# A change to a kernel

A Trainium2 kernel in raw Bass. Each change is traced through the code before it is run; then its result is given, and at the end why.

## The inputs

The reference program's inputs, by name, type and shape:

~~~text
x: float32 [3125, 64]
src: int32 [103125]
dst: int32 [103125]
edge_attr_16: float32 [103125, 16]
edge_attr_64: float32 [103125, 64]
edge_attr_9: float32 [103125, 9]
L0_gnn_W_in: float32 [64, 128]
L0_gnn_b_in: float32 [128]
L0_gnn_eW1: float32 [4, 256, 64]
L0_gnn_eb1: float32 [4, 64]
L0_gnn_eW2: float32 [4, 64, 64]
L0_gnn_eb2: float32 [4, 64]
L0_gnn_nW1: float32 [4, 192, 128]
L0_gnn_nb1: float32 [4, 128]
L0_gnn_nW2: float32 [4, 128, 128]
L0_gnn_nb2: float32 [4, 128]
L0_gnn_W_out: float32 [128, 64]
L0_gnn_b_out: float32 [64]
L1_gnn_Wq: float32 [64, 128]
L1_gnn_Cqk: float32 [64, 9, 128]
L1_gnn_Cv: float32 [64, 9, 128]
L1_gnn_k_w1: float32 [64, 64]
L1_gnn_k_b1: float32 [64]
L1_gnn_k_w2: float32 [64, 128]
L1_gnn_k_b2: float32 [128]
L1_gnn_v_w1: float32 [64, 64]
L1_gnn_v_b1: float32 [64]
L1_gnn_v_w2: float32 [64, 128]
L1_gnn_v_b2: float32 [128]
L1_gnn_W_out: float32 [128, 64]
L1_gnn_W_self: float32 [64, 64]
L1_gnn_gamma: float32 [64]
L1_gnn_beta: float32 [64]
L2_gnn_W1: float32 [144, 64]
L2_gnn_b1: float32 [64]
L2_gnn_W2: float32 [64, 64]
L2_gnn_b2: float32 [64]
L2_gnn_W3: float32 [128, 64]
L2_gnn_b3: float32 [64]
~~~

## The kernel

This version passes the check below. Parts that the changes do not touch are left out, as marked.

~~~python
from contextlib import ExitStack
import concourse.bass as bass
from concourse import mybir
ALU = mybir.AluOpType
ACT = mybir.ActivationFunctionType
AX = mybir.AxisListType
F32 = mybir.dt.float32
BF16 = mybir.dt.bfloat16
I32 = mybir.dt.int32
P = 128
N = 3125
NE = 103125
NB = -(-N // P)
NPAD = NB * P
W = 8
EC = -(-NE // P)
# ... lines 17 to 23 left out
GT = 4
GE = GT * P
PER = {"s": 1, "d": 1}
TILES = {o: groups(PER[o]) * PER[o] for o in "sd"}
G = TILES["d"] // GT
D = 64
HID = 128
LAYERS = 4
AHEAD = 4
CH = 5
CHN = CH * P
HALF = CHN // 2
NCH = NB // CH
BIG = 1.0e30
NOKEY = 255
A, S = 16, 9
H, HD = 8, 16
# ... lines 41 to 43 left out
FD = F_NODE + 1
WD = OKV + FD
CHUNK = -(-TILES["d"] // (2 * (LAYERS - 1) * GT)) * GT
# ... lines 47 to 50 left out
EC8 = -(-EC // W) * W
KQ = 16
# ... lines 53 to 58 stand in the diff
        self.n = 0
    def at(self, ins, by=1):
        self.n += by
        ins.then_inc(self.sem, by)
class Turn:
    def __init__(self, n, unroll, t, j, fixed):
        self.n, self.u, self.t, self.j, self.fixed = n, unroll, t, j, fixed
    def live(self, s):
        return not self.fixed or 0 <= self.t - s < self.n
    def has(self, s, lag):
        return not self.fixed or self.t - s - lag >= 0
    def i(self, s):
        return self.t - s if self.fixed else self.t * self.u + (self.j - s)
    def buf(self, s, n=2):
        return (self.j - s) % n
    def uses(self, s, n=2):
        return (self.t - s) // n + 1 if self.fixed else self.t * (self.u // n) + (self.j - s) // n + 1
def turns(eng, n, depth, lead, body, unroll=2):
# ... lines 77 to 89 left out
def build(nc, x_in, src_in, dst_in, ea16, ea64, ea9, L0_W_in, L0_b_in, L0_eW1, L0_eb1, L0_eW2, L0_eb2, L0_nW1,
# ... lines 91 to 93 left out
    with ExitStack() as ctx:
        signals = {}
        def sig(name):
            if name not in signals:
                signals[name] = Signal(nc, ctx, name)
            return signals[name]
        def sb(name, shape, dt=F32):
            return ctx.enter_context(nc.sbuf_tensor(name, shape, dt))
        def dram(name, shape, dt=F32):
            return nc.dram_tensor(name, shape, dt, kind="Internal").ap()
        PS = ctx.enter_context(nc.psum_tensor("psum", [P, 8 * 512], F32))
        bank = [PS[:, b * 512:(b + 1) * 512] for b in range(8)]
        pe, dve, act, pool, sp = nc.tensor, nc.vector, nc.scalar, nc.gpsimd, nc.sync
        done = sig("dve_step")
        loaded = sig("loaded")
        def join():
            nc.all_engine_barrier()
        def meet():
            nc.multi_engine_barrier([mybir.EngineType.PE, mybir.EngineType.DVE, mybir.EngineType.Activation, mybir.EngineType.SP])
        def step(ins):
            done.at(ins)
            dve.wait_ge(done.sem, done.n)
# ... lines 116 to 121 left out
        ident = sb("ident", [P, P])
        lane = sb("lane", [P, 1])
        node_iota = sb("node_iota", [P, P])
        ones = sb("ones", [P, P])
        before = sb("before", [P, P])
# ... lines 127 to 130 left out
        shT = dram("shT", [S, TILES["d"] * P])
        nodeT = dram("nodeT", [1 + TILES["d"] * P])
# ... lines 133 to 138 stand in the diff
            iota_done.at(pool.iota(lane[:], [[0, 1]], base=0, channel_multiplier=1, allow_small_or_imprecise_dtypes=True))
# ... lines 140 to 151 left out
        def split_bias(row3, parts3, work):
            hi, mid, low, left = work
# ... lines 154 to 160 left out
        slots, keyrow, gidx, key, blk = {}, {}, {}, {}, {}
# ... lines 162 to 167 left out
        xn = sb("xn", [P, NB, D])
        xT = sb("xT", [D, NPAD])
        xc = sb("xc", [P, CH * D])
        xr = dram("xr", [NPAD, D])
        sq = sb("sq", [P, NB, D])
# ... lines 173 to 176 left out
        ptab = sb("ptab", [P, NB * D])
# ... lines 178 to 194 left out
        def tmp(name, shape, dt=F32):
            return pre.enter_context(nc.sbuf_tensor(name, shape, dt))
# ... lines 197 to 212 stand in the diff
        pattern = tmp("pattern", [P, WD])
        tile_ends = tmp("tile_ends", [1, NB], I32)
        table = tmp("table", [P, TILES["s"], 2])
# ... lines 216 to 218 left out
        cnt = tmp("cnt", [P, NB])
        first = tmp("first", [P, NB])
        itot = tmp("itot", [P, NB], I32)
        ngr = tmp("ngr", [P, NB])
        gend = tmp("gend", [P, NB])
        hit = tmp("hit", [P, 7, NB])
# ... lines 225 to 230 stand in the diff
        kvw2 = tmp("kvw2", [P, OKV])
        kvb2r = tmp("kvb2r", [3, OKV])
        kvb2 = tmp("kvb2", [3, OKV], BF16)
        kvb2w = split_work("kvb2w", OKV, tmp)
        hi8, lo8, node8, pos8 = bucket8, pos8, onesw8, rank8
# ... lines 236 to 238 left out
        def ts(name, shape, dt=F32):
            return sorting.enter_context(nc.sbuf_tensor(name, shape, dt))
# ... lines 241 to 451 left out
            def turn(k):
                if k.live(0):
                    if k.has(0, 2):
                        dve.wait_ge(counted.sem, counted.n + k.i(0) - 1)
                    digits_of(k, 0)
# ... lines 457 to 461 left out
            def turn(k):
                if k.live(0):
                    i, j = k.i(0), k.buf(0)
                    pe.wait_ge(digits.sem, digits.n + i + 1)
                    pe.nop(nofuse=True)
                    for t in range(W):
                        ins = pe.matmul(bank[3][:, 0:NB], oh_lo[j][:, t, :], oh_hi[j][:, t, :], start=False, stop=True, skip_group_check=True)
                    ins.then_inc(counted.sem, 1)
# ... lines 470 to 479 left out
            def turn(k):
                if k.live(0):
                    i, j = k.i(0), k.buf(0)
                    if k.has(0, 2):
                        sp.wait_ge(turned_lo.sem, turned_lo.n + i - 1)
                        sp.nop(nofuse=True)
                    sp.dma_start(lo_bc[j][:], lorow[bass.ds(i * (W * P), W * P)].partition_broadcast(P)).then_inc(lo_in[j].sem, 16)
                    if k.has(0, 2):
                        sp.wait_ge(tie_set.sem, tie_set.n + i - 1)
                        sp.nop(nofuse=True)
                    sp.dma_start(node_bc[j][:], noderow[bass.ds(i * (W * P), W * P)].partition_broadcast(P)).then_inc(node_in[j].sem, 16)
# ... lines 491 to 518 left out
            def turn(k):
                if k.live(1):
                    i, j = k.i(1), k.buf(1)
                    act.wait_ge(prefixed.sem, prefixed.n + i + 1)
                    if k.has(1, 2):
                        act.wait_ge(gathered.sem, gathered.n + i - 1)
                    act.copy(snap[j][:], bank[4][:, 0:(W + 1) * NB]).then_inc(snapped.sem, 1)
# ... lines 526 to 791 left out
        def features_sp(g):
# ... lines 793 to 797 left out
            for to, in_ in ((sh_in[j], ea9), (attr_in[j], ea16)):
                for p0, p1 in WHOLE:
                    feats_in[j].at(sp.dma_start(to[p0:p1, :, :].rearrange("p c f -> p (c f)"),
                                                in_[p0 * EC:p1 * EC, :].rearrange("(p c) f -> p c f", c=EC)[:, c0:c0 + FC, :].rearrange("p c f -> p (c f)")), 16)
                if tail > 0:
# ... lines 803 to 808 stand in the diff
            for j in range(2):
# ... lines 810 to 816 left out
        def keys_pe(o, at):
            pe.wait_ge(done.sem, at)
# ... lines 819 to 840 left out
        def factor_pe():
            pe.wait_ge(done.sem, biases_split)
            pe.wait_ge(weights_in.sem, weights_in.n)
# ... lines 844 to 849 stand in the diff
                    pe.wait_ge(e_relu.sem, e_relu.n + i + 1)
# ... lines 851 to 874 left out
        def factor_act():
# ... lines 876 to 878 left out
            def turn(k):
# ... lines 880 to 892 left out
                if k.live(5):
                    i, j = k.i(5), k.buf(5, AHEAD)
                    lo = 2 + 4 * k.buf(5)
# ... lines 896 to 929 left out
        keys_dve("s", keyt)
# ... lines 931 to 938 stand in the diff
            e_loaded[j].n += 16 * sum(loads[j::AHEAD])
# ... lines 940 to 945 left out
        def net_buffers(of):
            stack = ctx.enter_context(ExitStack())
            def nb(name, shape, dt=F32):
                return stack.enter_context(nc.sbuf_tensor(f"{name}_{of}", shape, dt))
# ... lines 950 to 952 left out
        net, gi, gx, msg, h1, pre_s, aggT, ohs = net_buffers("l0")
        chunks = ctx.enter_context(ExitStack())
        chunk = [chunks.enter_context(nc.sbuf_tensor(f"chunk{j}", [P, CHUNK, FD], F32)) for j in range(2)]
        turnedc = [chunks.enter_context(nc.sbuf_tensor(f"turnedc{j}", [GT * FD, CHUNK // GT * P], F32)) for j in range(2)]
        qst_b = chunks.enter_context(nc.sbuf_tensor("qst_b", [P, CH, D], F32))
        def edge_messages(o, local, feature=None, opening={}):
# ... lines 959 to 961 left out
            gi_set, oht_set, oh_set, local_done, pre_done, pre_turned, silu1, second, silu2, summed, added = (sig(x) for x in names)
            keys_in = [sig(f"keys_in{j}") for j in range(2)]
            rows_in = [sig(f"rows_in{j}") for j in range(AHEAD)]
# ... lines 965 to 984 left out
                def turn(k):
                    if k.live(0):
                        i, j = k.i(0), k.buf(0, AHEAD)
                        pool.wait_ge(gi_set.sem, gi_set.n + i + 1)
                        if k.has(0, AHEAD):
                            pool.wait_ge(pre_done.sem, pre_done.n + i - (AHEAD - 1))
                        pool.nop(nofuse=True)
                        for c_ in range(W):
                            pool.indirect_dma_start(gx[j][:, c_, :], None, xr, bass.IndirectOffsetOnAxis(ap=gi[j][:, c_:c_ + 1], axis=0)).then_inc(rows_in[j].sem, 16)
                turns(pool, n, depth, lead, turn, AHEAD)
            def messages_pe():
                def turn(k):
# ... lines 997 to 1023 left out
                    if k.live(4):
# ... lines 1025 to 1030 left out
                        for q in range(GT):
                            ins = pe.matmul(bank[2][:, q * P:(q + 1) * P], h1[:, q * P:(q + 1) * P], w2[:], start=False, stop=True,
                                            skip_group_check=True)
# ... lines 1034 to 1046 left out
            def messages_act():
                def turn(k):
# ... lines 1049 to 1056 left out
                    if feature and k.live(3):
# ... lines 1058 to 1061 left out
                        act.copy(feT[:], bank[4][0:4 * FD, 0:2 * P]).then_inc(fe_kept.sem, 1)
                    if k.live(4):
                        i, j = k.i(4), k.buf(4)
                        act.wait_ge(second.sem, second.n + i + 1)
                        if k.has(4, 2):
                            act.wait_ge(summed.sem, summed.n + i - 1)
                        act.activation(msg[j][:], bank[2][:, :], ACT.Silu).then_inc(silu2.sem, 1)
# ... lines 1069 to 1074 stand in the diff
                            dve.wait_ge(rows_in[j].sem, rows_in[j].n + (k.uses(0, AHEAD) - 1) * (16 * W))
                        dve.tensor_copy(gi[j][:], gidx[o][:, bass.ds(i * W, W)]).then_inc(gi_set.sem, 1)
                    if k.live(3):
                        i, j = k.i(3), k.buf(3)
                        dve.wait_ge(keys_in[j].sem, keys_in[j].n + k.uses(3) * 16)
                        if k.has(3, 1):
                            dve.wait_ge(local_done.sem, local_done.n + i)
                        dve.tensor_scalar(oht[:], kr[j][:], lane[:, 0:1], None, ALU.is_equal).then_inc(oht_set.sem, 1)
                    if k.live(5):
                        i, j = k.i(5), k.buf(5)
                        if k.has(5, 2):
                            dve.wait_ge(summed.sem, summed.n + i - 1)
# ... lines 1087 to 1137 left out
        def blocks_of(eng, o, i, tiles=W):
            ng = tiles // PER[o]
            return nc.values_load_multi_w_load_instructions(
                blk[o][0:1, bass.ds(i * ng, ng)], engines=[eng.engine], min_val=0, max_val=NB - 1,
                skip_runtime_bounds_check_because="each counts those of the NB - 1 inner block ends that lie at or before its group")[1]
# ... lines 1143 to 1344 left out
        def features_out_sp(l):
            sp.wait_ge(chunk_kept.sem, chunk_kept.n)
            sp.nop(nofuse=True)
            for h in range(2):
                t0, w = chunk_part(l, h)
                to = shT[:, t0 * P:(t0 + w) * P].rearrange("s (g t e) -> s t g e", t=GT, e=P)
                rows_out.at(sp.dma_start(slot_rows[:, t0 * FD:(t0 + w) * FD], chunk[h][:, 0:w, :].rearrange("p t r -> p (t r)")), 16)
                to_n = nodeT[1 + t0 * P:1 + (t0 + w) * P].rearrange("(a g t e) -> a t g e", a=1, t=GT, e=P)
                for t in range(GT):
                    features_out.at(sp.dma_start(to_n[:, t, :, :], turnedc[h][t * FD + F_NODE:t * FD + F_NODE + 1, 0:w // GT * P].rearrange("s (g e) -> s g e", e=P)), 16)
                    features_out.at(sp.dma_start(to[:, t, :, :], turnedc[h][t * FD + F_SH:t * FD + F_SH + S, 0:w // GT * P].rearrange("s (g e) -> s g e", e=P)), 16)
# ... lines 1356 to 1361 stand in the diff
            layer(l)
# ... lines 1363 to 1366 left out
        def t1(name, shape, dt=F32):
            return ctx1.enter_context(nc.sbuf_tensor(name, shape, dt))
# ... lines 1369 to 1399 left out
        def weights2_sp():
# ... lines 1401 to 1405 left out
            for k in range(2):
                loaded.at(sp.dma_start(w2[k * D:(k + 1) * D, k * D:(k + 1) * D], L2_W2), 16)
            loaded.at(sp.dma_start(b2r[:], L2_b2.partition_broadcast(3)), 16)
# ... lines 1409 to 1420 stand in the diff
        sp.wait_ge(loaded.sem, loaded.n)
        sp.wait_ge(features_out.sem, features_out.n)
        sp.wait_ge(rows_out.sem, rows_out.n)
        sp.nop(nofuse=True)
# ... lines 1425 to 1506 left out
        depth1, lead1 = 4, 7
# ... lines 1508 to 1510 left out
        def logits_sp():
            def turn(k):
                if k.live(0):
                    i, j = k.i(0), k.buf(0)
                    upto(sp, "oht1_set", k, 0, 2)
                    sp.nop(nofuse=True)
                    sp.dma_start(kr[j][:, 0:GE], keyrow["d"][bass.ds(i * GE, GE)].partition_broadcast(P)).then_inc(keys_in1[j].sem, 16)
                    upto(sp, "xa_set", k, 0, 2)
                    sp.nop(nofuse=True)
                    for s_ in range(S - 1):
                        sp.dma_start(shb[j][s_ % 2 * D:(s_ % 2 + 1) * D, s_ // 2, :],
                                     shT[s_:s_ + 1, bass.ds(i * GE, GE)].rearrange("a n -> (a n)").partition_broadcast(D)).then_inc(feat_in1[j].sem, 16)
            turns(sp, G, depth1, lead1, turn, AHEAD)
        def logits_pool():
            def turn(k):
                if k.live(0):
                    i, j, r = k.i(0), k.buf(0), k.buf(0, AHEAD)
                    upto(pool, "gi1_set", k, 0)
                    upto(pool, "turned1", k, 0, AHEAD)
                    upto(pool, "gx_read", k, 0, AHEAD)
# ... lines 1531 to 1537 stand in the diff
                    j, p = k.buf(3), t // 2
# ... lines 1539 to 1666 left out
        for j in range(2):
            keys_in1[j].n += 16 * (G // 2)
            wrows_in[j].n += 16 * (G // 2)
            feat_in1[j].n += 16 * (S - 1) * (G // 2)
# ... lines 1671 to 1677 stand in the diff
            return loop3.enter_context(nc.sbuf_tensor(name, shape, dt))
# ... lines 1679 to 1760 left out
        def exp_act():
            act.wait_ge(less_set.sem, less_set.n + MQ // 4)
            for c in range(4):
                part_ = attall[:, c * TILES["d"] * H // 4:(c + 1) * TILES["d"] * H // 4]
# ... lines 1765 to 1784 left out
        exp_act()
# ... lines 1786 to 1792 stand in the diff
        dve.memset(acc_odd[:], 0.0)
        loop2 = ExitStack()
        def t3(name, shape, dt=F32):
            return loop2.enter_context(nc.sbuf_tensor(name, shape, dt))
        v_in = [t3(f"v_in{j}", [P, W, H * HD]) for j in range(AHEAD)]
        msg1 = [t3(f"amsg{j}", [P, W, AW]) for j in range(2)]
# ... lines 1799 to 1805 stand in the diff
        acc_set = sig("part_added")
# ... lines 1807 to 1811 left out
        def sums_sp():
            def turn(k):
                if k.live(0):
                    i, r = k.i(0), k.buf(0, AHEAD)
                    upto(sp, "msg_set", k, 0, AHEAD)
                    sp.nop(nofuse=True)
                    sp.dma_start(v_in[r][:].rearrange("p t f -> p (t f)"), vtab[:, bass.ds(i * (W * H * HD), W * H * HD)]).then_inc(v_here[r].sem, 16)
            turns(sp, G2, depth2, lead2, turn, AHEAD)
        def sums_pe():
            def turn(k):
                if k.live(2):
                    i, j = k.i(2), k.buf(2)
                    upto(pe, "oh1_set", k, 2)
                    upto(pe, "msg_set", k, 2)
                    upto(pe, "exs", k, 2)
                    if k.has(2, 2):
                        pe.wait_ge(acc_set.sem, acc_set.n + (i - 1) * W)
                    pe.nop(nofuse=True)
                    for t in range(W):
                        ins = pe.matmul(psum_of(j, t), ohs2[j][:, t, :], msg1[j][:, t, :], start=True, stop=True)
                    ins.then_inc(s1["summed1"].sem, 1)
            turns(pe, G2, depth2, lead2, turn, AHEAD)
        def sums_act():
            def turn(k):
                if k.live(1):
                    i, j = k.i(1), k.buf(1)
                    upto(act, "summed1", k, 1, 2)
                    act.nop(nofuse=True)
                    act.copy(msg1[j][:, :, 0:H * (HD + 1)].rearrange("p t (h d) -> p t h d", h=H)[:, :, :, HD],
                             attall[:, bass.ds(i * (W * H), W * H)].rearrange("p (t h) -> p t h", h=H)).then_inc(s1["exs"].sem, 1)
# ... lines 1842 to 1872 left out
            s1[x].n += G2
# ... lines 1874 to 1880 stand in the diff
        upd, updT = hcur, z1T
# ... lines 1882 to 1919 left out
        def update1_act():
            for i in range(NCH):
# ... lines 1922 to 1924 left out
                act.copy(updT[:], PS[:, 0:CHN]).then_inc(evicted.sem, 1)
        update1_dve()
        update1_pe()
# ... lines 1928 to 1934 stand in the diff
        by_f = "p b f -> p f b"
        all_summed = sig("all_summed")
        step(dve.tensor_reduce(part[:], att_o[:].rearrange(by_f), AX.X, ALU.add))
        pe.wait_ge(done.sem, done.n)
# ... lines 1939 to 1945 left out
        pe.wait_ge(done.sem, done.n)
# ... lines 1947 to 1959 left out
        net, gi, gx, msg, h1, pre_s, aggT, ohs = net_buffers("l2")
        fe = [sb(f"fe{j}", [P, W * FD]) for j in range(2)]
        feT = sb("feT", [4 * FD, 2 * P])
# ... lines 1963 to 1974 stand in the diff
            sd_done.at(act.activation(dinv[:], dinv[:], ACT.Sqrt))
# ... lines 1976 to 1978 left out
        def gather_p_features(i):
            bl = blocks_of(pe, "d", i)
            for c_ in range(2):
                for half in range(2):
                    at = (2 * c_ + half) * P
                    pe.matmul(bank[0][:, at:at + P], feT[:, c_ * P:(c_ + 1) * P], w1e[half],
                              start=at == 0, stop=True, skip_group_check=True)
            for t in range(W):
# ... lines 1987 to 1993 stand in the diff
            def bias(i):
                dve.wait_ge(product.sem, product.n + i + 1)
                dve.tensor_tensor(qs[i % 2][:], bank[i % 2][:, 0:CH * D].rearrange("p (b f) -> p b f", f=D),
                                  b3[:].unsqueeze(1).broadcast_to([P, CH, D]), ALU.add).then_inc(biased.sem, 1)
# ... lines 1998 to 2021 left out
        update2_act()
# ... lines 2023 to 2106 stand in the diff
        result.at(sp.dma_start(out[(NB - 1) * P:N, :], xn[0:N - (NB - 1) * P, NB - 1, :]), 16)
        sp.wait_ge(result.sem, result.n)
        sp.nop(nofuse=True)
# ... lines 2110 to 2130 left out
~~~

## The check

Each version is built for the chip and then run in the instruction-level simulator with its race detector on. The run must end, and the outputs must be finite and agree with the reference within bounds. A version can fail by a data race, a semaphore race, a deadlock, NaN or inf, wrong values, a read of memory that it has not written, or a refusal by the build. The simulator fills memory that was never written with NaN and refuses most reads of bytes that still belong to an earlier tile.

## Change 1, to the kernel above

~~~diff
--- before.py
+++ after.py
@@ -53,6 +53,15 @@
 MQ = TILES["d"] // KQ
 LQ = MQ * P
 assert MQ * KQ == TILES["d"] and KQ * H == P
+TW = TILES["s"]
+PT = (NE + NB * NB * (P - 1)) // P
+PT = -(-PT // W) * W
+NG16 = TW // (2 * W)
+EMPTY = float(NOKEY * P + P - 1)
+COUNT_AT, RANK_AT = 46, 120
+LAG = 10
+SIDE = 2
+assert NG16 * 2 * W == TW
 class Signal:
     def __init__(self, nc, ctx, name):
         self.sem = ctx.enter_context(nc.semaphore("s_" + name))
@@ -133,6 +142,9 @@
         lorow = dram("lorow", [EC8 * P], BF16)
         noderow = dram("noderow", [EC8 * P])
         xr2 = dram("xr2", [NPAD, XW])
+        pair_slots = dram("pair_slots", [PT * P, 1])
+        pair_blk = dram("pair_blk", [PT])
+        pair_row = sb("pair_row", [P, TW], I32)
         iota_done = sig("iota")
         def constants_pool():
             iota_done.at(pool.iota(node_iota[:], [[1, P]], base=0, channel_multiplier=0, allow_small_or_imprecise_dtypes=True))
@@ -197,16 +209,18 @@
         NG = EC // FC
         src = tmp("src", [P, EC], I32)
         dst = tmp("dst", [P, EC], I32)
-        bucket8 = tmp("bucket", [P, EC8])
+        bucket8 = tmp("bucket", [P, TW])
         bucket = bucket8[:, 0:EC]
-        member = tmp("member", [P, EC])
-        onesw8 = tmp("onesw", [P, EC8])
+        member_w = tmp("member", [P, TW])
+        member = member_w[:, 0:EC]
+        onesw8 = tmp("onesw", [P, TW])
         onesw = onesw8[:, 0:EC]
-        rank8 = tmp("rank", [P, EC8])
+        rank8 = tmp("rank", [P, TW])
         rank = rank8[:, 0:EC]
-        pos8 = tmp("pos", [P, EC8])
+        pos8 = tmp("pos", [P, TW])
         pos = pos8[:, 0:EC]
-        ibuf = tmp("ibuf", [P, EC], I32)
+        ibuf_w = tmp("ibuf", [P, TW], I32)
+        ibuf = ibuf_w[:, 0:EC]
         row = {o: tmp(f"row_{o}", [P, EC], I32) for o in "sd"}
         rec_s = tmp("rec_s", [P, EC, 2])
         low_d = tmp("low_d", [P, EC], I32)
@@ -225,6 +239,8 @@
         gb = tmp("gb", [P, 7])
         gcol = tmp("gcol", [P, 7])
         keyt = tmp("keyt", [P, 8 * P], BF16)
+        before_b = tmp("before_b", [P, P], BF16)
+        ones_b = tmp("ones_b", [P, 1], BF16)
         EW = 4
         kvw1 = tmp("kvw1", [D, 2 * D])
         kvb1 = tmp("kvb1", [P, 1])
@@ -803,6 +819,173 @@
                     feats_in[j].at(sp.dma_start(
                         to[P - 1:P, 0:tail, :].rearrange("a c f -> a (c f)"),
                         in_[(P - 1) * EC + c0:(P - 1) * EC + c0 + tail, :].rearrange("(a c) f -> a (c f)", a=1)), 16)
+        hot_set, pair_step, diag_set, pair_picked = sig("hot_set"), sig("pair_step"), sig("diag_set"), sig("pair_picked")
+        pair_counted, pair_sums, pair_ranked, pair_out = sig("pair_counted"), sig("pair_sums"), sig("pair_ranked"), sig("pair_out")
+        hot_room = sq[:].rearrange("p b f -> p (b f)")
+        rec_flat, table_flat = rec_s[:].rearrange("p c r -> p (c r)"), table[:].rearrange("p t r -> p (t r)")
+        tile_no, upto_tile, prod = rec_flat[0:NB, 0:PT], table_flat[0:NB, 0:PT], table_flat[:, 0:2 * W * NB]
+        tile_blk, of_tile, sums_t = node8[0:NB, :], rank8[0:NB, :], member_w[0:NB, :]
+        pair_base = lo8[0:NB, :]
+        base_T, pair_ends = hit[0:NB, 0, :], hit[0:NB, 1, :]
+        spread_ps = PS[0:NB, 4 * 512:4 * 512 + TW]
+        def hot(u, n):
+            lo = u % (16 // n) * n * W * NB // 2
+            return hot_room[:, lo:lo + n * W * NB // 2].bitcast(BF16).rearrange("p (t b) -> p t b", b=NB)
+        def diag(u):
+            lo = u % 6 * 2 * W * NB
+            return rec_flat[0:NB, lo:lo + 2 * W * NB] if u % 6 < 4 else table_flat[0:NB, lo - 6 * W * NB:lo - 4 * W * NB]
+        def pairs_step(ins):
+            pair_step.at(ins)
+            dve.wait_ge(pair_step.sem, pair_step.n)
+        def pairs_dve(i):
+            if i == COUNT_AT - 1:
+                step(dve.tensor_scalar(ibuf_w[:], gidx["s"][:], 7, None, ALU.logical_shift_right))
+                dve.tensor_copy(before_b[:], before[:])
+                dve.memset(ones_b[:], 1.0)
+                dve.tensor_copy(rank8[0:1, :], blk["s"][0:1, 0:TW])
+                step(dve.tensor_scalar(member_w[:], key["s"][:], float(NOKEY), float(P), ALU.is_ge, ALU.mult))
+                step(dve.tensor_tensor(hi8[:], member_w[:], ibuf_w[:], ALU.add))
+            u = i - COUNT_AT
+            if 0 <= u < NG16 // 2:
+                if u >= 4:
+                    dve.wait_ge(pair_counted.sem, u - 3)
+                hot_set.at(dve.tensor_tensor(hot(u, 4), node_iota[:, 0:NB].unsqueeze(1).broadcast_to([P, 4 * W, NB]),
+                                             hi8[:, u * 4 * W:(u + 1) * 4 * W].unsqueeze(2).broadcast_to([P, 4 * W, NB]), ALU.is_equal))
+            if i == 76:
+                dve.wait_ge(pair_counted.sem, NG16 // 2)
+                pairs_step(dve.tensor_copy(sums_t, spread_ps))
+            if i == 82:
+                dve.wait_ge(pair_sums.sem, 1)
+                step(dve.tensor_copy(tile_blk, spread_ps))
+                dve.tensor_scalar(of_tile, tile_blk, lane[0:NB, 0:1], None, ALU.is_equal)
+                dve.memset(table_flat[0:NB, TW:TW + 1], 0.0)
+                step(dve.tensor_tensor(table_flat[0:NB, TW + 1:2 * TW], tile_blk[:, 1:TW], tile_blk[:, 0:TW - 1], ALU.is_equal))
+            if i == 83:
+                step(dve.tensor_tensor_scan(pair_base, table_flat[0:NB, TW:2 * TW], sums_t, 0.0, ALU.mult, ALU.add))
+                step(dve.tensor_tensor(pair_base, pair_base, sums_t, ALU.subtract))
+            if 84 <= i < 93:
+                for b in range((i - 84) * 3, min((i - 83) * 3, NB)):
+                    step(dve.scalar_tensor_tensor(table_flat[0:NB, 0:TW], tile_blk, float(b), sums_t, ALU.is_equal, ALU.mult,
+                                                  accum_out=cnt[0:NB, b:b + 1]))
+            if i == 93:
+                step(dve.tensor_scalar(itot[0:NB, :], cnt[0:NB, :], float(P - 1), None, ALU.add))
+                step(dve.tensor_scalar(itot[0:NB, :], itot[0:NB, :], 7, None, ALU.logical_shift_right))
+                step(dve.tensor_copy(ngr[0:NB, :], itot[0:NB, :]))
+                step(dve.tensor_tensor_scan(gend[0:NB, :], ones[0:NB, 0:NB], ngr[0:NB, :], 0.0, ALU.mult, ALU.add))
+                pairs_step(dve.tensor_tensor(first[0:NB, :], gend[0:NB, :], ngr[0:NB, :], ALU.subtract))
+            if i == 98:
+                step(dve.memset(upto_tile, 1.0))
+                step(dve.tensor_tensor_scan(tile_no, upto_tile, upto_tile, -1.0, ALU.mult, ALU.add))
+            if i == 99:
+                dve.wait_ge(pair_sums.sem, 2)
+                step(dve.tensor_copy(gb[0:NB, 0:1], bank[4][0:NB, 0:1]))
+                step(dve.tensor_scalar(first[0:NB, :], first[0:NB, :], gb[0:NB, 0:1], None, ALU.add))
+                step(dve.tensor_tensor(pair_ends, first[0:NB, :], ngr[0:NB, :], ALU.add))
+                pairs_step(dve.tensor_scalar(first[0:NB, :], first[0:NB, :], float(P), None, ALU.mult))
+            if i == 105:
+                dve.wait_ge(pair_sums.sem, 3)
+                pairs_step(dve.tensor_copy(base_T, bank[4][0:NB, 32:32 + NB]))
+            if i == 111:
+                dve.wait_ge(pair_sums.sem, 4)
+                pairs_step(dve.tensor_tensor(pair_base, pair_base, spread_ps, ALU.add))
+            if i == 100:
+                step(dve.tensor_scalar(upto_tile, tile_no, pair_ends[:, 0:1], None, ALU.is_ge))
+            if 100 <= i < 113:
+                for b in range(max(2 * (i - 100), 1), min(2 * (i - 99), NB)):
+                    step(dve.scalar_tensor_tensor(upto_tile, tile_no, pair_ends[:, b:b + 1], upto_tile, ALU.is_ge, ALU.add))
+            if i == 113:
+                step(dve.tensor_scalar(tile_no, upto_tile, float(NB), None, ALU.is_ge))
+                pairs_step(dve.scalar_tensor_tensor(upto_tile, tile_no, float(1024 - NB), upto_tile, ALU.mult, ALU.add))
+            if i == 119:
+                dve.wait_ge(pair_sums.sem, 5)
+                dve.tensor_scalar(member_w[0:1, 0:512], bank[4][0:1, :], float((NB - 1) * 1025), None, ALU.min)
+                pairs_step(dve.tensor_scalar(node8[0:1, 0:512], bank[5][0:1, :], float((NB - 1) * 1025), None, ALU.min))
+            if i == 124:
+                dve.wait_ge(pair_sums.sem, 6)
+                pairs_step(dve.tensor_scalar(rank8[0:1, 0:PT - 1024], bank[4][0:1, 0:PT - 1024], float((NB - 1) * 1025), None, ALU.min))
+            u = i - RANK_AT - 8
+            if 0 <= u < NG16:
+                dve.wait_ge(pair_ranked.sem, u + 1)
+                step(dve.tensor_tensor(prod.rearrange("p (t b) -> p t b", b=NB), bank[4 + u % 2][:, 0:2 * W * NB].rearrange("p (t b) -> p t b", b=NB),
+                                       hot(u, 2), ALU.mult))
+                pair_picked.at(dve.tensor_reduce(hi8[:, u * 2 * W:(u + 1) * 2 * W], prod.rearrange("p (t b) -> p t b", b=NB), AX.X, ALU.add))
+                dve.wait_ge(pair_picked.sem, pair_picked.n)
+            u = i - RANK_AT
+            if 0 <= u < NG16:
+                hot_set.at(dve.tensor_tensor(hot(u, 2), node_iota[:, 0:NB].unsqueeze(1).broadcast_to([P, 2 * W, NB]),
+                                             hi8[:, u * 2 * W:(u + 1) * 2 * W].unsqueeze(2).broadcast_to([P, 2 * W, NB]), ALU.is_equal))
+                if u >= 6:
+                    dve.wait_ge(pair_ranked.sem, u - 5)
+                diag_set.at(dve.tensor_tensor(diag(u).rearrange("p (t b) -> p t b", b=NB), ident[0:NB, 0:NB].unsqueeze(1).broadcast_to([NB, 2 * W, NB]),
+                                              pair_base[:, u * 2 * W:(u + 1) * 2 * W].unsqueeze(2).broadcast_to([NB, 2 * W, NB]), ALU.mult))
+            if i == RANK_AT + 8 + NG16:
+                step(dve.tensor_copy(ibuf_w[:], hi8[:]))
+                step(dve.tensor_scalar(pair_row[:], ibuf_w[:], P - 1, None, ALU.bitwise_and))
+                step(dve.tensor_scalar(ibuf_w[:], ibuf_w[:], 7, None, ALU.logical_shift_right))
+            if i == RANK_AT + 9 + NG16:
+                step(dve.scalar_tensor_tensor(lo8[:], pair_row[:], float(PT), ibuf_w[:], ALU.mult, ALU.add))
+                step(dve.tensor_scalar(hi8[:], key["s"][:], float(NOKEY), float(2 * PT * P), ALU.is_ge, ALU.mult))
+                step(dve.tensor_tensor(pair_row[:], lo8[:], hi8[:], ALU.add))
+                pairs_step(dve.memset(rec_flat[:, 0:PT], EMPTY))
+        def pairs_pe(t):
+            u = t - COUNT_AT - LAG
+            if 0 <= u < NG16 // 2:
+                pe.wait_ge(hot_set.sem, u + 1)
+                pe.nop(nofuse=True)
+                for k in range(4 * W):
+                    c = u * 4 * W + k
+                    ins = pe.matmul(spread_ps[:, c:c + 1], hot(u, 4)[:, k, :], ones_b[:], start=True, stop=True, skip_group_check=True)
+                pair_counted.at(ins)
+            if t == 76 + LAG:
+                pe.wait_ge(pair_step.sem, 1)
+                pe.nop(nofuse=True)
+                for lo, hi in ((0, 512), (512, TW)):
+                    ins = pe.matmul(spread_ps[:, lo:hi], ones[0:1, 0:NB], rank8[0:1, lo:hi], start=True, stop=True)
+                pair_sums.at(ins)
+            if t == 93 + LAG:
+                pe.wait_ge(pair_step.sem, 2)
+                pe.nop(nofuse=True)
+                pair_sums.at(pe.matmul(bank[4][0:NB, 0:1], before[0:NB, 0:NB], gend[0:NB, NB - 1:NB], start=True, stop=True))
+            if t == 99 + LAG:
+                pe.wait_ge(pair_step.sem, 3)
+                pe.nop(nofuse=True)
+                pair_sums.at(pe.transpose(bank[4][0:NB, 32:32 + NB], first[0:NB, :], ident[0:NB, 0:NB]))
+            if t == 105 + LAG:
+                pe.wait_ge(pair_step.sem, 4)
+                pe.nop(nofuse=True)
+                for lo, hi in ((0, 512), (512, TW)):
+                    ins = pe.matmul(spread_ps[:, lo:hi], base_T, of_tile[:, lo:hi], start=True, stop=True)
+                pair_sums.at(ins)
+            if t == 113 + LAG:
+                pe.wait_ge(pair_step.sem, 6)
+                pe.nop(nofuse=True)
+                for h in range(2):
+                    ins = pe.matmul(bank[4 + h][0:1, :], ones[0:NB, 0:1], upto_tile[:, h * 512:(h + 1) * 512], start=True, stop=True)
+                pair_sums.at(ins)
+            if t == 119 + LAG:
+                pe.wait_ge(pair_step.sem, 7)
+                pe.nop(nofuse=True)
+                pair_sums.at(pe.matmul(bank[4][0:1, 0:PT - 1024], ones[0:NB, 0:1], upto_tile[:, 1024:PT], start=True, stop=True))
+            u = t - RANK_AT - LAG
+            if 0 <= u < NG16:
+                pe.wait_ge(hot_set.sem, NG16 // 2 + u + 1)
+                pe.wait_ge(diag_set.sem, u + 1)
+                pe.wait_ge(pair_step.sem, 8)
+                if u >= 2:
+                    pe.wait_ge(pair_picked.sem, u - 1)
+                pe.nop(nofuse=True)
+                to = bank[4 + u % 2][:, 0:2 * W * NB]
+                pe.matmul(to, before_b[:], hot(u, 2).rearrange("p t b -> p (t b)"), start=True, stop=True, skip_group_check=True)
+                pair_ranked.at(pe.matmul(to, ones[0:NB, :], diag(u), start=False, stop=True, skip_group_check=True))
+        def pairs_sp():
+            sp.wait_ge(pair_step.sem, 8)
+            sp.nop(nofuse=True)
+            for lo, from_ in ((0, member_w), (512, node8), (1024, rank8)):
+                w = min(512, PT - lo)
+                pair_out.at(sp.dma_start(pair_blk[lo:lo + w].rearrange("(a n) -> a n", a=1), from_[0:1, 0:w]), 16)
+            sp.wait_ge(pair_step.sem, 9)
+            sp.nop(nofuse=True)
+            pair_out.at(sp.dma_start(pair_slots.rearrange("(p t) r -> p (t r)", p=P), rec_flat[:, 0:PT]), 16)
         whole, left = TILES["s"] // P, TILES["s"] % P
         table_in, keys_turned, keys_copied, keys_out = sig("table_in"), sig("keys_turned"), sig("keys_copied"), sig("keys_out")
         def table_s_sp():
@@ -844,6 +1027,7 @@
             def turn(k):
                 if k.t == keys_at:
                     keys_pe("s", table_kept)
+                pairs_pe(k.t)
                 if k.live(5):
                     i, j = k.i(5), k.buf(5)
                     lo = 2 + 4 * j
@@ -931,8 +1115,10 @@
         keys_sp("s", keyt)
         for g in range(8, NG):
             features_sp(g)
+        pairs_sp()
         for i in range(records_at, nf):
             records_dve(i)
+            pairs_dve(i)
         for x in namesf:
             sig(x).n += nf
         for j in range(AHEAD):
@@ -1069,6 +1255,8 @@
                 turns(act, n, depth, lead, turn, AHEAD)
             def messages_dve():
                 def turn(k):
+                    if k.fixed and k.t == 7 and "dve" in opening:
+                        opening["dve"]()
                     if k.live(0):
                         i, j = k.i(0), k.buf(0, AHEAD)
                         if k.has(0, AHEAD):
@@ -1356,6 +1544,7 @@
         def scatters_end():
             for j in range(AHEAD):
                 sp.wait_ge(e_gone[j].sem, e_gone[j].n)
+            sp.wait_ge(pair_out.sem, pair_out.n)
             sp.nop(nofuse=True)
         scatters_end()
         for l in range(LAYERS):
@@ -1409,12 +1598,25 @@
             loaded.at(sp.dma_start(w3a, L2_W3[0:D, :]), 16)
             loaded.at(sp.dma_start(w3b, L2_W3[D:2 * D, :]), 16)
             loaded.at(sp.dma_start(b3[:], rows(L2_b3)), 16)
+        pair_set, pair_gone = sig("pair_set"), [sig(f"pair_gone{j}") for j in range(2)]
+        def pair_values_dve():
+            step(dve.tensor_scalar(gidx["s"][:], gidx["s"][:], P - 1, None, ALU.bitwise_and))
+            pair_set.at(dve.scalar_tensor_tensor(key["s"][:], key["s"][:], float(P), gidx["s"][:], ALU.mult, ALU.add))
+        def pair_scatter_pool(c):
+            j = c % 2
+            if c >= 16:
+                pool.wait_ge(pair_gone[j].sem, 16 * (c // 2 - 7))
+                pool.nop(nofuse=True)
+            pair_gone[j].at(pool.indirect_dma_start(
+                pair_slots, bass.IndirectOffsetOnAxis(ap=pair_row[:, c:c + 1], axis=0), key["s"][:, c:c + 1], None,
+                bounds_check=PT * P - 1, oob_is_err=False), 16)
         weights1_act()
         weights1_sp()
         keyt_d = kr[0]
         keys_pe("d", done.n)
         layernorm(xn)
         x_rows_sp()
+        pair_values_dve()
         keys_dve("d", keyt_d)
         keys_sp("d", keyt_d)
         transpose_nodes(xn, xT)
@@ -1531,7 +1733,12 @@
                     pool.nop(nofuse=True)
                     for t in range(GT):
                         pool.indirect_dma_start(gx2[r][:, t, :], None, xr2, bass.IndirectOffsetOnAxis(ap=gi1[j][:, t:t + 1], axis=0)).then_inc(rows_in1[r].sem, 16)
-            turns(pool, G, depth1, lead1, turn, AHEAD)
+                    for c in range(SIDE * i, SIDE * (i + 1)):
+                        pair_scatter_pool(c)
+            pool.wait_ge(pair_set.sem, pair_set.n)
+            turns(pool, G, depth1, G + depth1, turn, AHEAD)
+            for c in range(SIDE * G, TW):
+                pair_scatter_pool(c)
         def logits_pe():
             def main_x(k, t):
                 if k.live(3):
@@ -1671,7 +1878,7 @@
             v_out[j].n += 16 * (G // 2)
             sp.wait_ge(v_out[j].sem, v_out[j].n)
             sp.nop(nofuse=True)
-        join()
+        meet()
         loop1.close()
         loop3 = ExitStack()
         def t4(name, shape, dt=F32):
@@ -1786,7 +1993,7 @@
         for x in (rows_turned1, rows_kept1, back_turned, less_set):
             x.n += MQ // 4
         ex_set.n += 4
-        join()
+        meet()
         loop3.close()
         acc, acc_odd = t1("acc", [P, NB * AW]), t1("acc_odd", [P, NB * AW])
         dve.memset(acc[:], 0.0)
@@ -1799,7 +2006,7 @@
         ohs2 = [oh, t3("oh_c", [P, W, P])]
         for j in range(2):
             dve.memset(msg1[j][:], 1.0)
-        join()
+        meet()
         G2 = TILES["d"] // W
         names2 = ["oh1_set", "msg_set", "exs", "summed1"]
         s1 = {x: sig(x) for x in names2}
@@ -1874,7 +2081,7 @@
         acc_set.n += G2 * W
         for j in range(AHEAD):
             v_here[j].n += 16 * len(range(j, G2, AHEAD))
-        join()
+        meet()
         loop2.close()
         att_o = t1("att_o", [P, NB, D])
         den = t1("den", [P, CH * H])
@@ -1928,7 +2135,7 @@
         update1_act()
         for x in (upd_set, turned, evicted, copied, product):
             x.n += NCH
-        join()
+        meet()
         part = t1("part", [P, D])
         mu = t1("mu", [P, D])
         across = [P, NB, D]
@@ -1963,12 +2170,22 @@
         qst_c = sb("qst_c", [P, CH, D])
         dinv = sb("dinv", [P, NB])
         some = sb("some", [P, NB])
-        conv = sb("conv", [P, NB * D])
+        pair_val = sb("pair_val", [P, PT])
+        pair_int = sb("pair_int", [P, PT], I32)
+        pair_from, pair_to = sb("pair_from", [P, PT]), sb("pair_to", [P, PT])
+        blk_val = sb("blk_val", [1, PT])
+        blk_int = sb("blk_int", [1, PT], I32)
+        blk_from, blk_to = sb("blk_from", [1, PT], I32), sb("blk_to", [1, PT], I32)
+        x_parts = sb("x_parts", [P, 3, NB * D], BF16)
+        from_hot = [sb(f"from_hot{j}", [P, W, P], BF16) for j in range(2)]
+        to_hot = [sb(f"to_hot{j}", [P, W, P], BF16) for j in range(2)]
+        links = [sb(f"links{j}", [P, W, P], BF16) for j in range(2)]
+        zero_b = sb("zero_b", [1, 512], BF16)
         step(dve.memset(aggT[:], 0.0))
         transpose_nodes(xn, xT)
         node_products(xT, w1n)
         def degrees():
-            dve.memset(conv[:], 0.0)
+            dve.memset(zero_b[:], 0.0)
             dve.tensor_scalar(some[:], deg[:], 0.0, None, ALU.is_gt)
             var_done.at(dve.tensor_scalar(dinv[:], deg[:], 1.0, None, ALU.max))
             act.wait_ge(var_done.sem, var_done.n)
@@ -1987,7 +2204,29 @@
                 ins = pe.matmul(bank[0][:, t * D:(t + 1) * D], oht[:, t * P:(t + 1) * P],
                                 ptab[:, bass.ds(bl[t // PER["d"]] * D, D)], start=False, stop=True, skip_group_check=True)
             return ins
-        edge_messages("d", gather_p_features, feature=True, opening={"chunk": degrees})
+        pair_in = sig("pair_in")
+        def pairs_in_sp():
+            for j in range(2):
+                sp.wait_ge(pair_gone[j].sem, pair_gone[j].n)
+            sp.nop(nofuse=True)
+            pair_in.at(sp.dma_start(pair_val[:], pair_slots.rearrange("(p t) r -> p (t r)", p=P)), 16)
+            pair_in.at(sp.dma_start(blk_val[:], pair_blk.rearrange("(a n) -> a n", a=1)), 16)
+        def pairs_split_dve():
+            dve.wait_ge(pair_in.sem, pair_in.n)
+            for val, whole_, high, low in ((pair_val, pair_int, pair_from, pair_to), (blk_val, blk_int, blk_from, blk_to)):
+                bits = 7 if val is pair_val else 10
+                step(dve.tensor_copy(whole_[:], val[:]))
+                if bits == 7:
+                    step(dve.tensor_scalar(pair_val[:].bitcast(I32), whole_[:], bits, None, ALU.logical_shift_right))
+                    step(dve.tensor_copy(high[:], pair_val[:].bitcast(I32)))
+                    step(dve.tensor_scalar(whole_[:], whole_[:], P - 1, None, ALU.bitwise_and))
+                    step(dve.tensor_copy(low[:], whole_[:]))
+                else:
+                    step(dve.tensor_scalar(high[:], whole_[:], 1023, None, ALU.bitwise_and))
+                    step(dve.tensor_scalar(low[:], whole_[:], bits, None, ALU.logical_shift_right))
+                    step(dve.tensor_scalar(high[:], high[:], D, None, ALU.mult))
+                    step(dve.tensor_scalar(low[:], low[:], D, None, ALU.mult))
+        edge_messages("d", gather_p_features, feature=True, opening={"chunk": degrees, "sp": pairs_in_sp, "dve": pairs_split_dve})
         biased, silu_done = sig("biased"), sig("silu_done")
         qs = [qst, qst_c]
         def update2_dve():
@@ -2023,84 +2262,95 @@
         for x in (product, biased, silu_done):
             x.n += NCH
         layernorm(xn)
-        cv3 = conv[:].rearrange("p (b f) -> p b f", f=D)
+        cv3 = PS[:, 0:NB * D].rearrange("p (b f) -> p b f", f=D)
         dinv_b = dinv[:].unsqueeze(2).broadcast_to([P, NB, D])
-        step(dve.tensor_tensor(sq[:], xn[:], dinv_b, ALU.mult))
-        sp.wait_ge(done.sem, done.n)
-        sp.nop(nofuse=True)
-        loaded.at(sp.dma_start(xr.rearrange("(b p) f -> p b f", p=P), sq[:]), 16)
-        sp.wait_ge(loaded.sem, loaded.n)
-        sp.nop(nofuse=True)
-        join()
-        n3 = TILES["d"] // W
-        names3 = ("gi_set", "oh_set", "summed", "added")
-        gi_set, oh_set, summed, added = (sig(x) for x in names3)
-        tile_added = sig("part_added")
-        rows_in3 = [sig(f"rows_in{j}") for j in range(AHEAD)]
+        meet()
+        n3 = PT // W
+        names3 = ("from_set", "to_set", "linked", "link_kept", "applied")
+        from_set, to_set, linked, link_kept, applied = (sig(x) for x in names3)
+        parts_set = sig("parts_set")
+        depth3, lead3 = 3, 4
+        def conv_parts_dve():
+            flat = "p b f -> p (b f)"
+            left = ptab[:]
+            step(dve.tensor_tensor(sq[:], xn[:], dinv_b, ALU.mult))
+            step(dve.tensor_copy(x_parts[:, 0, :], sq[:].rearrange(flat)))
+            step(dve.tensor_tensor(left, sq[:].rearrange(flat), x_parts[:, 0, :], ALU.subtract))
+            step(dve.tensor_copy(x_parts[:, 1, :], left))
+            parts_set.at(dve.tensor_tensor(x_parts[:, 2, :], left, x_parts[:, 1, :], ALU.subtract))
         def conv_pool():
             def turn(k):
                 if k.live(0):
-                    i, j = k.i(0), k.buf(0, AHEAD)
-                    pool.wait_ge(gi_set.sem, gi_set.n + i + 1)
-                    if k.has(0, AHEAD):
-                        pool.wait_ge(summed.sem, summed.n + i - (AHEAD - 1))
-                    pool.nop(nofuse=True)
-                    for c_ in range(W):
-                        pool.indirect_dma_start(gx[j][:, c_, :], None, xr, bass.IndirectOffsetOnAxis(ap=gi[j][:, c_:c_ + 1], axis=0)).then_inc(rows_in3[j].sem, 16)
-            turns(pool, n3, 4, 6, turn, AHEAD)
-        def conv_pe():
-            def turn(k):
-                if k.live(3):
-                    i, j, b = k.i(3), k.buf(3, AHEAD), k.buf(3)
-                    pe.wait_ge(oh_set.sem, oh_set.n + i + 1)
-                    pe.wait_ge(rows_in3[j].sem, rows_in3[j].n + k.uses(3, AHEAD) * (16 * W))
-                    if k.has(3, 2):
-                        pe.wait_ge(added.sem, added.n + i - 1)
-                    pe.nop(nofuse=True)
-                    for t in range(W):
-                        ins = pe.matmul(bank[b][:, t * D:(t + 1) * D], ohs[b][:, t, :], gx[j][:, t, :], start=True, stop=True)
-                    ins.then_inc(summed.sem, 1)
-            turns(pe, n3, 4, 6, turn, AHEAD)
+                    i, j = k.i(0), k.buf(0)
+                    if k.has(0, 2):
+                        pool.wait_ge(linked.sem, linked.n + i - 1)
+                    pool.tensor_tensor(
+                        to_hot[j][:], node_iota[:].unsqueeze(1).broadcast_to([P, W, P]),
+                        pair_to[:, bass.ds(i * W, W)].unsqueeze(2).broadcast_to([P, W, P]), ALU.is_equal).then_inc(to_set.sem, 1)
+            turns(pool, n3, depth3, lead3, turn)
         def conv_dve():
             def turn(k):
                 if k.live(0):
-                    i, j = k.i(0), k.buf(0, AHEAD)
-                    if k.has(0, AHEAD):
-                        dve.wait_ge(rows_in3[j].sem, rows_in3[j].n + (k.uses(0, AHEAD) - 1) * (16 * W))
-                    dve.tensor_copy(gi[j][:], gidx["d"][:, bass.ds(i * W, W)]).then_inc(gi_set.sem, 1)
+                    i, j = k.i(0), k.buf(0)
+                    if k.has(0, 2):
+                        dve.wait_ge(linked.sem, linked.n + i - 1)
+                    dve.tensor_tensor(
+                        from_hot[j][:], node_iota[:].unsqueeze(1).broadcast_to([P, W, P]),
+                        pair_from[:, bass.ds(i * W, W)].unsqueeze(2).broadcast_to([P, W, P]), ALU.is_equal).then_inc(from_set.sem, 1)
+            turns(dve, n3, depth3, lead3, turn)
+        def conv_pe():
+            for b in range(4):
+                pe.matmul(bank[b][:, :], zero_b[0:1, 0:P], zero_b[:], start=True, stop=True, skip_group_check=True)
+            pe.wait_ge(parts_set.sem, parts_set.n)
+            def blocks(row_, i):
+                return nc.values_load_multi_w_load_instructions(
+                    row_[0:1, bass.ds(i * W, W)], engines=[pe.engine], min_val=0, max_val=(NB - 1) * D,
+                    skip_runtime_bounds_check_because="a tile's blocks are clamped to the last block")[1]
+            def turn(k):
+                if k.live(1):
+                    i, j = k.i(1), k.buf(1)
+                    pe.wait_ge(from_set.sem, from_set.n + i + 1)
+                    pe.wait_ge(to_set.sem, to_set.n + i + 1)
+                    if k.has(1, 2):
+                        pe.wait_ge(link_kept.sem, link_kept.n + i - 1)
+                    pe.nop(nofuse=True)
+                    for t in range(W):
+                        at = (4 + 2 * j) * 512 + t * P
+                        ins = pe.matmul(PS[:, at:at + P], from_hot[j][:, t, :], to_hot[j][:, t, :], start=True, stop=True)
+                    ins.then_inc(linked.sem, 1)
                 if k.live(3):
-                    i, b = k.i(3), k.buf(3)
-                    if k.has(3, 2):
-                        dve.wait_ge(summed.sem, summed.n + i - 1)
-                    dve.tensor_tensor(
-                        ohs[b][:], node_iota[:].unsqueeze(1).broadcast_to([P, W, P]),
-                        key["d"][:, bass.ds(i * W, W)].unsqueeze(2).broadcast_to([P, W, P]), ALU.is_equal).then_inc(oh_set.sem, 1)
-                if k.live(4):
-                    i, j = k.i(4), k.buf(4)
-                    dve.wait_ge(summed.sem, summed.n + i + 1)
-                    if k.has(4, 1):
-                        dve.wait_ge(added.sem, added.n + i)
-                    dve.nop(nofuse=True)
-                    for t, b in enumerate(blocks_of(dve, "d", i)):
-                        a = conv[:, bass.ds(b * D, D)]
-                        ins = dve.tensor_tensor(a, a, bank[j][:, t * D:(t + 1) * D], ALU.add)
-                        if t < W - 1:
-                            ins.then_inc(tile_added.sem, 1)
-                            dve.wait_ge(tile_added.sem, tile_added.n + i * (W - 1) + (t + 1))
-                            dve.nop(nofuse=True)
-                    ins.then_inc(added.sem, 1)
-            turns(dve, n3, 4, 6, turn, AHEAD)
+                    i, j = k.i(3), k.buf(3)
+                    pe.wait_ge(link_kept.sem, link_kept.n + i + 1)
+                    pe.nop(nofuse=True)
+                    of, to = blocks(blk_from, i), blocks(blk_to, i)
+                    for t in range(W):
+                        for part_ in range(3):
+                            ins = pe.matmul(PS[:, bass.ds(to[t], D)], links[j][:, t, :], x_parts[:, part_, bass.ds(of[t], D)],
+                                            start=False, stop=True, skip_group_check=True)
+                    ins.then_inc(applied.sem, 1)
+            turns(pe, n3, depth3, lead3, turn)
+        def conv_act():
+            def turn(k):
+                if k.live(2):
+                    i, j = k.i(2), k.buf(2)
+                    act.wait_ge(linked.sem, linked.n + i + 1)
+                    if k.has(2, 2):
+                        act.wait_ge(applied.sem, applied.n + i - 1)
+                    at = (4 + 2 * j) * 512
+                    act.copy(links[j][:, 0:GT, :], PS[:, at:at + 512].rearrange("p (t e) -> p t e", e=P))
+                    act.copy(links[j][:, GT:W, :], PS[:, at + 512:at + 1024].rearrange("p (t e) -> p t e", e=P)).then_inc(link_kept.sem, 1)
+            turns(act, n3, depth3, lead3, turn)
+        conv_parts_dve()
         conv_pool()
+        conv_dve()
         conv_pe()
-        conv_dve()
+        conv_act()
         for x in names3:
             sig(x).n += n3
-        tile_added.n += n3 * (W - 1)
-        for j in range(AHEAD):
-            rows_in3[j].n += 16 * W * len(range(j, n3, AHEAD))
-        join()
-        step(dve.tensor_tensor(cv3, cv3, dinv_b, ALU.mult))
-        step(dve.tensor_tensor(xn[:], xn[:], cv3, ALU.add))
+        dve.wait_ge(applied.sem, applied.n)
+        cv_sb = sq[:]
+        step(dve.tensor_tensor(cv_sb, cv3, dinv_b, ALU.mult))
+        step(dve.tensor_tensor(xn[:], xn[:], cv_sb, ALU.add))
         layernorm(xn)
         result = sig("keys_out")
         result.at(sp.dma_start(out[0:(NB - 1) * P, :].rearrange("(b p) f -> p b f", p=P), xn[:, 0:NB - 1, :]), 16)
~~~

### Trace

1. Hunks in diff order.
   - Constants: PT, NG16, COUNT_AT, RANK_AT, LAG, SIDE.
   - DRAM `pair_slots` and `pair_blk`; SBUF `pair_row`; several scratch tensors widened to TW.
   - `before_b`, `ones_b`.
   - `pairs_dve`, `pairs_pe`, `pairs_sp`: banks 4 and 5, scratch views of `sq`, `rec_s`, `table`; semaphores `hot_set`, `pair_step`, `diag_set`, `pair_picked`, `pair_counted`, `pair_sums`, `pair_ranked`, `pair_out`.
   - `opening["dve"]` at turn 7; a `pair_out` wait in `scatters_end`.
   - `pair_values_dve`, `pair_scatter_pool`; the Pool logits loop becomes `lead = G + depth1`.
   - Five `join()` become `meet()`, without Pool.
   - New layer-2 buffers, the split of packed values, and a convolution as matmuls into banks 0 to 3.

2. Sizes. NE = 103125 and NB = 25, so PT = (103125 + 79375)//128 = 1425, rounded to 1432. The body of `groups` is left out; a padded count of 832 agrees with both asserts and gives NG16 = 52, G = 208. `hot(u, 4)` takes 400 words in 4 slots and `hot(u, 2)` 200 words in 8, exactly the 1600 words of `sq`. `diag` slots 0 to 3 end at word 1600 of the 1612 in `rec_flat`; slots 4 and 5 are `table_flat` 400:800 and 800:1200, clear of `prod` at 0:400. `spread_ps` covers 832 words of banks 4 and 5, split at 512. All views fit.

3. Can the counting part deadlock? DVE at i = 46+u waits for count matmul u-4, done by PE at turn 52+u. The preceding PE turn, 51+u, is at item 46+u in its stage 5 and needs no later record, and `records_dve(i)` precedes `pairs_dve(i)`. The DVE wait is therefore reachable. The single steps (76 to PE turn 86, waited at 82; 113 to 123, waited at 119) have the same six-turn distance. No cycle.

4. `pair_step` numbers: 1 at i=76, 2 at 93, 3 at 99, 4 at 105, 5 at 111, 6 at 113, 7 at 119, 8 at 124, 9 at the end. PE waits 1, 2, 3, 4, 6, 7, 8; `pairs_sp` waits 8 and 9. Every PE rewrite of bank 4 follows the DVE read: turn 115 after the copy of step 4, turn 123 after step 6, turn 129 after step 7, ranks after step 8. Ordered.

5. Ranking reuse. For i = 120+u, the first block handles u-8: it waits `pair_ranked` u-7, multiplies by `hot(u-8)`, and `step` waits. Only then does `hot(u)` rewrite that slot. `diag(u)` waits u-5, which covers u-6, its former user. PE waits `pair_picked` u-1 before rewriting the bank of u-2. `diag(4)` lands on `upto_tile` words 400:800, whose PE read ended at the i=119 wait; `diag(5)` reaches past 1024 after the i=124 wait. Closed.

6. Meaning of block numbers. A count matmul puts `gidx` block on partitions; `cnt[:, b]` indexes the key block b. A finished partition adds 1024, the current one adds b, so the sum is 1024·(gidx block) + (key block). `blk_from` takes `& 1023` (key block), `blk_to` takes `>> 10`. `pair_from` is value >> 7 = key, `pair_to` is gidx & 127. These agree. The clamp 24·1025 = 24600 equals the last valid pair. Empty slots hold 32767: from = 255 matches no lane.

7. Accumulation bits. Count columns each use `start=True`; per the Trainium skill (PSUM), that clears bits, not data, so earlier columns stay. The rank pair is start=True then start=False on the same 400 columns. Operands are bf16 on one and fp32 on the other, each matching internally. Closed.

8. Scatter. `pair_row` = (rank & 127)·PT + (rank >> 7), matching the "(p t)" read; empties add 2·PT·P and fall beyond `bounds_check`. Values stay below 2^24. Ranks are unique, so no index repeats. The EMPTY fill is waited by `pair_out` in `scatters_end`, before the layers; the Pool waits `pair_set` before scattering.

9. Is the throttle a semaphore race? At c = 16, `pair_gone[0]` has 8 DMAs issued and the wait asks for 16. The Trainium skill (DMA) warns that DMAs sharing a semaphore can fill each other's counts. Nothing is read or reused on this wait: sources are not rewritten and the consumer, `pairs_in_sp`, waits the full total on both semaphores. Data is safe whichever increments meet it. Whether the detector reports such a partial wait is not settled by the printed lines; this stays the main doubt.

10. Pool without barriers. After logits the Pool still reads `pair_row` and `key["s"]`. `pair_row` comes from `sb`, outside the closed loop stacks; `key["s"]` is allocated in left-out lines. Its gathers into `gx2` are awaited by their consumers before `meet()`. In layer 2 it waits `gi_set` before touching `gi` or `gx`, which DVE sets after the meets. For `conv_pool`, `pair_to` is written on DVE at turn 7, and later `gi_set` increments are waited by the Pool, so it is ordered. `to_hot` is new memory under the same ordering.

11. Does `opening["dve"]` run? It needs turn 7 to be a fixed turn; the lead of `edge_messages` and the handling of the "sp" key are left out. With fewer than 8 fixed turns at the start the split would not run and `pair_from` would be unwritten. The deciding lines are not shown. The same holds for `turns` with lead 212.

12. Convolution. `conv_pe` zeroes banks 0 to 3 with 128 rows and 512 columns, then all adds are start=False; each 64-wide slice starts at a multiple of 64, so it stays in one bank. Links use banks 4+2j and 5+2j. Turn t links i = t-1 and waits ACT's copy of t-3, which waits applied of t-5, done at turn t-2: no cycle. `links[j]` is rewritten after `applied` i-1. Both ACT copies precede the increment on a FIFO engine. Link entries are small counts, exact in bf16; three bf16 parts carry the fp32 value. The final DVE read waits `applied` in full. The Pool touches no PSUM.

13. Space. New layer-2 buffers add about 69 KB per partition against 6.4 KB removed, with the loop stacks closed; the total cannot be formed.

14. Weighing. The block arithmetic, the bank hand-overs and the barrier reductions close. The riskiest access is the Pool's scatter stream across the reduced barriers, closed by `sp.wait_ge(pair_gone[j].sem, pair_gone[j].n)`. Remaining doubts are the partial `pair_gone` wait and the unseen lead. The forecast is that it passes.

Verdict before the run: it passes the check (chance of passing: 66 in 100).

### Result

The version was refused by the build.

~~~text
AssertionError: tensor_tensor on nc.gpsimd: is_equal with in0 dt.float32, in1 dt.float32 and out dt.bfloat16 has no Pool-engine datapath: with a floating-point out the Pool engine runs only pow, or add, subtract and mult on floating-point inputs (neuron-cc: NCC_IBIR766 "the Pool engine only supports pow/add/subtract/mult for float TensorTensor", or NCC_IXCG966 / NCC_IXCG083 when in0 is a 32- or 64-bit integer); use nc.vector.tensor_tensor
  line 2344, in build: conv_pool()
  line 2290, in conv_pool: turns(pool, n3, depth3, lead3, turn)
  line 92, in turns: body(Turn(n, unroll, t, t % unroll, True))
  line 2287, in turn: pool.tensor_tensor(
~~~

## Trying a fix

The build refuses a `tensor_tensor` on `nc.gpsimd` that runs `is_equal` on two fp32 inputs with a bf16 output: the Pool engine has only pow, add, subtract and mult there. The traceback leads through `turns` to the body of `conv_pool`, which compares `node_iota` with `pair_to` into `to_hot`, allocated as BF16. The change added the compare, `pair_to` and `to_hot`. A repair can fill the same `to_hot` and raise `to_set` from an engine that compares. DVE already does so for `from_hot`, behind the same `linked` wait, so both compares belong in one turn of `conv_dve`. Calling the old loop on DVE first would hang: its third turn waits for `linked`, which PE raises only after `from_set`. No other printed Pool line compares tensors.

~~~diff
--- before.py
+++ after.py
@@ -2279,14 +2279,4 @@
             step(dve.tensor_copy(x_parts[:, 1, :], left))
             parts_set.at(dve.tensor_tensor(x_parts[:, 2, :], left, x_parts[:, 1, :], ALU.subtract))
-        def conv_pool():
-            def turn(k):
-                if k.live(0):
-                    i, j = k.i(0), k.buf(0)
-                    if k.has(0, 2):
-                        pool.wait_ge(linked.sem, linked.n + i - 1)
-                    pool.tensor_tensor(
-                        to_hot[j][:], node_iota[:].unsqueeze(1).broadcast_to([P, W, P]),
-                        pair_to[:, bass.ds(i * W, W)].unsqueeze(2).broadcast_to([P, W, P]), ALU.is_equal).then_inc(to_set.sem, 1)
-            turns(pool, n3, depth3, lead3, turn)
         def conv_dve():
             def turn(k):
@@ -2295,4 +2285,7 @@
                     if k.has(0, 2):
                         dve.wait_ge(linked.sem, linked.n + i - 1)
+                    dve.tensor_tensor(
+                        to_hot[j][:], node_iota[:].unsqueeze(1).broadcast_to([P, W, P]),
+                        pair_to[:, bass.ds(i * W, W)].unsqueeze(2).broadcast_to([P, W, P]), ALU.is_equal).then_inc(to_set.sem, 1)
                     dve.tensor_tensor(
                         from_hot[j][:], node_iota[:].unsqueeze(1).broadcast_to([P, W, P]),
@@ -2342,5 +2335,4 @@
             turns(act, n3, depth3, lead3, turn)
         conv_parts_dve()
-        conv_pool()
         conv_dve()
         conv_pe()
~~~

DVE already compares the same dtypes into `from_hot`, so the refusal goes. `to_set` still rises once per turn, PE waits for both counts, and `linked` covers the reuse of both buffers; no space is added. The refusal hid the rest of the build and the whole simulation. The partial `pair_gone` wait, with eight scatters in flight on one semaphore, is the main risk; PE's sixteen block registers a turn are another. Passing is somewhat likelier than not. Chance of passing: 52 in 100.

The patched version failed with a semaphore race.

~~~text
SemaphoreRace: Pool (I-40444) waits for semaphore $198 s_pair_gone0 >= 3296, which can be met by Pool (I-40335) (incremented it to 3296) and also by Pool (I-40437) (incremented it to 3408): on hardware the wait may pass after either.
~~~

### A second try, on top of the first

The first fault is gone: the build ends and the simulator runs, and a fault it hid shows. Step 9 left it open. In `pair_scatter_pool` 3296 is 16 · (426//2 − 7), so the wait is that of c = 426, in the loop after `turns`. Its semaphore then has 213 scatters, 3408 in all; the wait counts 206, the last being c = 410. Seven more, up to c = 424, are issued before the wait and ordered neither after it nor after the counted ones, so their increments can stand in. A repair must wait for everything issued on a semaphore before adding to it. Batches of eight on alternating semaphores do that without new semaphores, and still let sixteen scatters run. The other printed wait on `pair_gone`, in `pairs_in_sp`, already asks for the total.

~~~diff
--- before.py
+++ after.py
@@ -1604,7 +1604,7 @@
             pair_set.at(dve.scalar_tensor_tensor(key["s"][:], key["s"][:], float(P), gidx["s"][:], ALU.mult, ALU.add))
         def pair_scatter_pool(c):
-            j = c % 2
-            if c >= 16:
-                pool.wait_ge(pair_gone[j].sem, 16 * (c // 2 - 7))
+            j = c // 8 % 2
+            if c >= 16 and c % 8 == 0:
+                pool.wait_ge(pair_gone[j].sem, pair_gone[j].n)
                 pool.nop(nofuse=True)
             pair_gone[j].at(pool.indirect_dma_start(
~~~

At the head of each batch `pair_gone[j].n` is the sum of all increments issued on that semaphore, and later ones follow the wait on the Pool, so none can stand in. `c` is a Python number, and `pairs_in_sp` still waits for both totals. No space or semaphore is added. Whatever the race stopped the simulator from reaching, in layer 1's tail and the new convolution, stays the risk; passing is likelier than not. Chance of passing: 72 in 100.

The patched version passed the check.

The run confirms both patches together under the check; the patched version was not run on a chip. The patch cures both faults. It gives up the Pool's share of the compares and a throttle that moved with each scatter. "A repair must wait for everything issued on a semaphore before adding to it" is false: the patch waits at batch heads, then adds eight. "In the loop after `turns`" rests on a left-out tile count; likely.

## Why change 1 failed

The build's message is the source of the rule: with a floating-point output, a `tensor_tensor` comparison on the Pool engine has no datapath, whatever the turn number, waits or sizes. Before the change the printed one-hot comparisons were on `dve`, where this form is accepted.

The second rule is about a wait for at least a count. An increment that it does not count cannot stand in for one that it does if it is ordered after the wait, or after the increments that it does count. Successive DMAs on one semaphore do not give that order: nothing is ordered across engines. The printed gather waits that the change kept ask for whole groups.

On a chip. The build refuses this version, so no program exists and nothing reaches a chip.

The trace in hindsight. Step 12 went wrong by omission: it followed the waits and banks of the convolution but did not put `pool.tensor_tensor(... ALU.is_equal)` against what the Pool engine can run. Step 10 asked about ordering and said "`to_hot` is new memory".

Step 9 named the right wait and left it open, and the first try's run settled it: the detector reports it. Its argument that no data hangs on the wait holds, since `pairs_in_sp` waits for the totals, but the check counts a semaphore race as a failure by itself. Step 14 then weighed that doubt too lightly.

Two counts were wrong without bearing on the result. In step 1, six `join()` lines become `meet()`, the sixth before the convolution, and the one after the convolution is removed. In step 3 the single steps do not all have the same six-turn distance: the one set at 119 is waited for at 124, on PE turn 129, which is still reachable.

To carry over. When a change moves or adds a compute instruction on the Pool engine, check the instruction and its ALU operation together with the input and output dtypes before tracing its waits: a `tensor_tensor` `is_equal` of float32 inputs into bfloat16 is refused there and accepted on VectorE. When a throttle waits on a semaphore that several DMAs in flight share, check that it asks for all the increments issued on it before the wait, or that those it leaves out are ordered after the wait or after the ones it counts.
